# A change to a kernel

A Trainium2 kernel in Tile for eight cores. Each change is traced through the code before it is run; then its result is given, and at the end why.

## The inputs

From the reference program:

~~~python
kernel_name = 'mk_prb_d1_jaxref_r4_8826d1'
_drawn_inputs = setup_float32
def setup_float32(seed: int=0):
    np.random.seed(seed)
    _w = jnp.asarray
    def _L0_attn_setup():
        import jax, jax.numpy as jnp
        import numpy as np
        DT_RANK = 64
        D_STATE = 16
        DIM_INNER = 256
        IN_FEATURES = 256
        def _combine(c1, c2):
            a1, b1 = c1
            a2, b2 = c2
            return (a1 * a2, a2 * b1 + b2)
        key = jax.random.key(0)
        ks = jax.random.split(key, 4)
        B, L = (4, 512)
        x = jax.random.normal(ks[0], (B, L, IN_FEATURES), dtype=jnp.float32)
        W_deltaBC = jax.random.normal(ks[1], (DT_RANK + 2 * D_STATE, IN_FEATURES), dtype=jnp.float32) / np.sqrt(IN_FEATURES)
        W_dt = jax.random.normal(ks[2], (DIM_INNER, DT_RANK), dtype=jnp.float32) / np.sqrt(DT_RANK)
        b_dt = jax.random.normal(ks[3], (DIM_INNER,), dtype=jnp.float32) * 0.01
        A_log = jnp.log(jnp.tile(jnp.arange(1, D_STATE + 1, dtype=jnp.float32), (DIM_INNER, 1)))
        D_param = jnp.ones((DIM_INNER,), dtype=jnp.float32)
        return {'x': x, 'W_deltaBC': W_deltaBC, 'W_dt': W_dt, 'b_dt': b_dt, 'A_log': A_log, 'D_param': D_param}
    _L0_attn_in = _L0_attn_setup()
    def _L0_ffn_setup():
        import jax, jax.numpy as jnp
        import numpy as np
        B, S, H, E, K, F = (4, 512, 256, 8, 128, 1024)
        key = jax.random.key(0)
        k0, k1, k2, k3 = jax.random.split(key, 4)
        sc = lambda d: 1.0 / np.sqrt(d).astype(np.float32)
        return {'x': jax.random.normal(k0, (B, S, H), jnp.float32), 'Wg': jax.random.normal(k1, (E, H), jnp.float32) * sc(H), 'W1': jax.random.normal(k2, (E, H, F), jnp.float32) * sc(H), 'b1': jnp.zeros((E, F), jnp.float32), 'W2': jax.random.normal(k3, (E, F, H), jnp.float32) * sc(F), 'b2': jnp.zeros((E, H), jnp.float32)}
    _L0_ffn_in = _L0_ffn_setup()
    _d = {'L0_attn_x': _L0_attn_in['x'], 'L0_attn_W_deltaBC': _L0_attn_in['W_deltaBC'], 'L0_attn_W_dt': _L0_attn_in['W_dt'], 'L0_attn_b_dt': _L0_attn_in['b_dt'], 'L0_attn_A_log': _L0_attn_in['A_log'], 'L0_attn_D_param': _L0_attn_in['D_param'], 'L0_ffn_Wg': _L0_ffn_in['Wg'], 'L0_ffn_W1': _L0_ffn_in['W1'], 'L0_ffn_b1': _L0_ffn_in['b1'], 'L0_ffn_W2': _L0_ffn_in['W2'], 'L0_ffn_b2': _L0_ffn_in['b2']}
    _x0 = _d['L0_attn_x']
    _d['L0_attn_x'] = jax.random.normal(jax.random.fold_in(jax.random.key(0), 1), (32, 512, 256), dtype=_x0.dtype)
    del _x0
    return _d
def setup_float32(seed=0):
    import zlib
    import numpy as np
    out = dict(_drawn_inputs(seed))
    spreads = {'L0_attn_D_param': (1.0, 0.2), 'L0_ffn_b1': (0.0, 0.8), 'L0_ffn_b2': (0.0, 0.764)}
    factors = {'L0_attn_b_dt': 8.0}
    for name, (base, spread) in spreads.items():
        noise = np.random.default_rng([zlib.crc32(name.encode()), seed]).standard_normal(out[name].shape)
        drawn = base * np.exp(spread * noise) if base else spread * noise
        out[name] = jnp.asarray(drawn.astype(out[name].dtype))
    for name, factor in factors.items():
        out[name] = (out[name] * factor).astype(out[name].dtype)
    return out
def setup_inputs():
    return {k: jnp.asarray(v).astype(jnp.bfloat16) for k, v in setup_float32(0).items()}
~~~

## The kernel

This version passes the check below.

~~~python
import concourse.bass as bass
import concourse.tile as tile
from concourse import mybir
from contextlib import ExitStack
dt = mybir.dt
bf = dt.bfloat16
f32 = dt.float32
u32 = dt.uint32
ALU = mybir.AluOpType
AF = mybir.ActivationFunctionType
ET = mybir.EngineType
NB, L, H = 4, 512, 256
E, KS, F = 8, 128, 1024
NS = 16
NT = NB * L // 128
EPS = 1e-5
LOOK = 14
def input_shard_spec():
    return {"L0_attn_x": (("core_a", "core_b", "hbm"), None, None)}
def kernel(tc, ins, outs):
    nc = tc.nc
    V, S, G, T, D = nc.vector, nc.scalar, nc.gpsimd, nc.tensor, nc.sync
    x_in = ins["L0_attn_x"]
    out = outs[0]
    with ExitStack() as st:
        cp = st.enter_context(tc.tile_pool(name="const", bufs=1))
        rp = st.enter_context(tc.tile_pool(name="rot", bufs=3))
        dp = st.enter_context(tc.tile_pool(name="dr", bufs=1, space=bass.MemoryType.DRAM))
        pb = st.enter_context(tc.tile_pool(name="pb", bufs=4, space=bass.MemoryType.PSUM))
        py = st.enter_context(tc.tile_pool(name="py", bufs=1, space=bass.MemoryType.PSUM))
        pf = st.enter_context(tc.tile_pool(name="pf", bufs=3, space=bass.MemoryType.PSUM))
        def pft(shape, dtype):
            return pf.tile(shape, dtype, name="pf", tag="pf")
        rank = nc.sync.partition_id()
        xt = cp.tile([128, NT, H], bf, name="xt")
        for b in range(NB):
            D.dma_start(out=xt[:, b * 4:(b + 1) * 4, :], in_=x_in[b].rearrange("(j p) h -> p j h", p=128))
        wn = cp.tile([96, H], bf, name="wn")
        S.dma_start(out=wn[:], in_=ins["L0_attn_W_deltaBC"][:, :])
        wg = cp.tile([8, H], bf, name="wg")
        S.dma_start(out=wg[:], in_=ins["L0_ffn_Wg"][:, :])
        wdt = cp.tile([128, 2, 64], bf, name="wdt")
        S.dma_start(out=wdt[:], in_=ins["L0_attn_W_dt"][:, :].rearrange("(t p) r -> p t r", p=128))
        vec = cp.tile([68, 128], bf, name="vec")
        S.dma_start(out=vec[0:2, :], in_=ins["L0_attn_b_dt"][:].rearrange("(t p) -> t p", p=128))
        S.dma_start(out=vec[2:4, :], in_=ins["L0_attn_D_param"][:].rearrange("(t p) -> t p", p=128))
        S.dma_start(out=vec[4:68, :], in_=ins["L0_ffn_b1"][:, :].rearrange("e (t p) -> (e t) p", p=128))
        alog = cp.tile([128, 2, NS], bf, name="alog")
        S.dma_start(out=alog[:], in_=ins["L0_attn_A_log"][:, :].rearrange("(t p) s -> p t s", p=128))
        b2r = cp.tile([1, E, H], bf, name="b2r")
        S.dma_start(out=b2r[:], in_=ins["L0_ffn_b2"][:, :].unsqueeze(0))
        ones = cp.tile([128, 128], bf, name="ones")
        V.memset(ones[:], 1.0)
        idb = cp.tile([128, 128], bf, name="idb")
        G.affine_select(out=idb[:], in_=ones[:], pattern=[[-1, 128]], compare_op=ALU.is_equal, fill=0.0, base=0, channel_multiplier=1)
        idf = cp.tile([128, 128], f32, name="idf")
        V.tensor_copy(out=idf[:], in_=idb[:])
        boff = cp.tile([128, NB, E], f32, name="boff")
        G.iota(boff[:], pattern=[[L, NB], [0, E]], base=0, channel_multiplier=0, allow_small_or_imprecise_dtypes=True)
        rev = cp.tile([128, 128], f32, name="rev")
        G.memset(rev[:], 1.0)
        G.affine_select(out=rev[:], in_=rev[:], pattern=[[1, 128]], compare_op=ALU.is_equal, fill=0.0, base=-127, channel_multiplier=1)
        iotf = rp.tile([128, L], f32, name="iotf", tag="hc", bufs=6)
        G.iota(iotf[:], pattern=[[1, L]], base=0, channel_multiplier=0, allow_small_or_imprecise_dtypes=True)
        ioth = cp.tile([128, L], dt.float16, name="ioth")
        G.tensor_copy(out=ioth[:], in_=iotf[:])
        mhalf = cp.tile([128, 4], f32, name="mhalf")
        V.memset(mhalf[:], -0.5)
        wT = cp.tile([128, 2, 96], bf, name="wT")
        wdT = cp.tile([64, 2, 128], bf, name="wdT")
        wgT = cp.tile([128, 2, 8], bf, name="wgT")
        vecT = cp.tile([128, 68], f32, name="vecT")
        ps = pft([128, 1024], bf)
        for h in range(2):
            T.transpose(ps[:, h * 96:(h + 1) * 96], wn[:, h * 128:(h + 1) * 128], idb[0:96, 0:96])
            T.transpose(ps[0:64, 256 + h * 128:256 + (h + 1) * 128], wdt[:, h, :], idb[:])
            T.transpose(ps[:, 512 + h * 8:512 + (h + 1) * 8], wg[:, h * 128:(h + 1) * 128], idb[0:8, 0:8])
        T.transpose(ps[:, 640:708], vec[:], idb[0:68, 0:68])
        V.tensor_copy(out=wgT[:], in_=ps[:, 512:528].rearrange("p (t c) -> p t c", t=2))
        V.tensor_copy(out=wT[:], in_=ps[:, 0:192].rearrange("p (t c) -> p t c", t=2))
        V.tensor_copy(out=wdT[:], in_=ps[0:64, 256:512].rearrange("p (t c) -> p t c", t=2))
        V.tensor_copy(out=vecT[:], in_=ps[:, 640:708])
        wTd = cp.tile([128, 2, 80], bf, name="wTd")
        V.tensor_copy(out=wTd[:, :, 0:64], in_=wT[:, :, 0:64])
        V.tensor_copy(out=wTd[:, :, 64:80], in_=wT[:, :, 80:96])
        A = cp.tile([128, 2, NS], f32, name="A")
        S.activation(out=A[:], in_=alog[:], func=AF.Exp)
        V.tensor_scalar(out=A[:], in0=A[:], scalar1=-1.0, scalar2=None, op0=ALU.mult)
        dD = cp.tile([128, 2, 128], bf, name="dD")
        for t in range(2):
            V.tensor_scalar(out=dD[:, t, :], in0=idb[:], scalar1=vecT[:, 2 + t:3 + t], scalar2=None, op0=ALU.mult)
        swg = cp.tile([128, 8], f32, name="swg")
        ps = pft([128, 512], f32)
        for h in range(2):
            T.matmul(ps[:, 0:8], lhsT=ones[:], rhs=wgT[:, h, :], start=h == 0, stop=h == 1)
        V.tensor_copy(out=swg[:], in_=ps[:, 0:8])
        st6 = cp.tile([128, NT, 6], f32, name="st6")
        mv = cp.tile([128, NT, 2], f32, name="mv")
        rstd = cp.tile([128, NT], f32, name="rstd")
        xn = [rp.tile([128, 4, H], bf, name="xn", tag="hc", bufs=6) for b in range(NB)]
        xT = rp.tile([128, 2, NB * L], bf, name="xT", tag="w", bufs=3)
        xnT = cp.tile([128, 2, NB * L], bf, name="xnT")
        lg = cp.tile([128, NT, 8], f32, name="lg")
        xnd = dp.tile([NB * L, H], bf, name="xnd")
        def pbt(shape, dtype):
            return pb.tile(shape, dtype, name="bp", tag="bp")
        for b in range(NB):
            for t in range(b * 4, b * 4 + 4):
                V.bn_stats(out=st6[:, t, :], in_=xt[:, t, :])
                V.bn_aggr(out=mv[:, t, :], in_=st6[:, t, :])
            sl = slice(b * 4, b * 4 + 4)
            V.tensor_scalar(out=rstd[:, sl], in0=mv[:, sl, 1], scalar1=EPS, scalar2=None, op0=ALU.add)
            G.tensor_tensor(out=rstd[:, sl], in0=rstd[:, sl], in1=mhalf[:], op=ALU.pow)
            p2 = pft([128, 1024], bf)
            for h in range(2):
                for j in range(4):
                    T.transpose(p2[:, (h * 4 + j) * 128:(h * 4 + j + 1) * 128], xt[:, b * 4 + j, h * 128:(h + 1) * 128], idb[:])
            S.copy(out=xT[:, :, b * L:(b + 1) * L], in_=p2[:].rearrange("p (h l) -> p h l", h=2))
            for t in range(b * 4, b * 4 + 4):
                (V if b == 0 else G).tensor_scalar(out=xn[b][:, t % 4, :], in0=xt[:, t, :], scalar1=mv[:, t, 0:1], scalar2=rstd[:, t:t + 1], op0=ALU.subtract, op1=ALU.mult)
        dlc = rp.tile([80, NB * L], bf, name="dlc", tag="hc", bufs=6)
        Bt = cp.tile([128, NT, NS], f32, name="Bt")
        cdr = dp.tile([16, NB * L], bf, name="cdr")
        delta = cp.tile([128, 2, NB * L], bf, name="delta")
        dx = rp.tile([128, 2, NB * L], bf, name="dx", tag="w", bufs=3)
        dxT = cp.tile([128, NT, H], bf, name="dxT")
        def project(b):
            sl = slice(b * L, (b + 1) * L)
            p1 = pbt([128, 1024], bf)
            for h in range(2):
                for j in range(4):
                    T.transpose(p1[:, (h * 4 + j) * 128:(h * 4 + j + 1) * 128], xn[b][:, j, h * 128:(h + 1) * 128], idb[:])
            S.copy(out=xnT[:, :, sl], in_=p1[:].rearrange("p (h l) -> p h l", h=2))
            p1 = pbt([128, 512], f32)
            for h in range(2):
                T.matmul(p1[0:80, :], lhsT=wTd[:, h, :], rhs=xnT[:, h, sl], start=h == 0, stop=h == 1)
            S.copy(out=dlc[:, sl], in_=p1[0:80, :])
            D.dma_start(out=cdr[:, sl], in_=dlc[64:80, sl])
            for t in range(2):
                p1 = pbt([128, 512], f32)
                T.matmul(p1[:], lhsT=wdT[:, t, :], rhs=dlc[0:64, sl], start=True, stop=True)
                last = S.activation(out=delta[:, t, sl], in_=p1[:], func=AF.Softplus, bias=vecT[:, t:t + 1])
            p1 = pft([128, 512], f32)
            for j in range(4):
                for h in range(2):
                    T.matmul(p1[:, j * NS:(j + 1) * NS], lhsT=xnT[:, h, b * L + j * 128:b * L + (j + 1) * 128], rhs=wT[:, h, 64:80], start=h == 0, stop=h == 1)
            S.copy(out=Bt[:, b * 4:b * 4 + 4, :], in_=p1[:, 0:4 * NS].rearrange("p (t s) -> p t s", t=4))
            (V if b == 0 else G).tensor_tensor(out=dx[:, :, sl], in0=delta[:, :, sl], in1=xnT[:, :, sl], op=ALU.mult)
            p1 = pft([128, 1024], bf)
            for t in range(2):
                for j in range(4):
                    T.transpose(p1[:, (j * 2 + t) * 128:(j * 2 + t + 1) * 128], dx[:, t, b * L + j * 128:b * L + (j + 1) * 128], idb[:])
            S.copy(out=dxT[:, b * 4:(b + 1) * 4, :], in_=p1[:].rearrange("p (j c) -> p j c", j=4))
            return last
        p2 = pft([128, 512], f32)
        for t in range(NT):
            for h in range(2):
                T.matmul(p2[:, t * 8:(t + 1) * 8], lhsT=xT[:, h, t * 128:(t + 1) * 128], rhs=wgT[:, h, :], start=h == 0, stop=h == 1)
        tmp = cp.tile([128, NT, 8], f32, name="tmp1")
        mxe = cp.tile([128, NT], f32, name="mxe")
        V.tensor_tensor(out=tmp[:], in0=mv[:, :, 0:1].to_broadcast([128, NT, 8]), in1=swg[:].unsqueeze(1).to_broadcast([128, NT, 8]), op=ALU.mult)
        V.tensor_tensor(out=lg[:], in0=p2[:, 0:NT * 8].rearrange("p (t s) -> p t s", t=NT), in1=tmp[:], op=ALU.subtract)
        V.tensor_tensor(out=lg[:], in0=lg[:], in1=rstd[:].unsqueeze(2).to_broadcast([128, NT, 8]), op=ALU.mult)
        V.tensor_reduce(out=mxe[:], in_=lg[:], axis=mybir.AxisListType.X, op=ALU.max)
        V.tensor_tensor(out=lg[:], in0=lg[:], in1=mxe[:].unsqueeze(2).to_broadcast([128, NT, 8]), op=ALU.subtract)
        S.activation(out=lg[:], in_=lg[:], func=AF.Exp)
        V.tensor_reduce(out=mxe[:], in_=lg[:], axis=mybir.AxisListType.X, op=ALU.add)
        V.reciprocal(out=mxe[:], in_=mxe[:])
        gt = cp.tile([128, 2, 2, NB, 8], f32, name="gt")
        lv = lg[:].rearrange("p (b g j) e -> p j b g e", b=NB, g=2)
        mx = mxe[:].rearrange("p (b g j) -> p j b g", b=NB, g=2)
        for j in range(2):
            V.tensor_tensor(out=gt[:, j].rearrange("p g b e -> p b g e"), in0=lv[:, j], in1=mx[:, j].unsqueeze(3).to_broadcast([128, NB, 2, 8]), op=ALU.mult)
        gw = [cp.tile([64, 256], f32, name="gw%d" % k) for k in range(2)]
        p1 = pft([128, 512], f32)
        for j in range(2):
            T.transpose(p1[0:64, j * 128:(j + 1) * 128], gt[:, j].rearrange("p g b e -> p (g b e)"), idf[:])
        V.tensor_copy(out=gw[0][:], in_=p1[0:64, 0:256])
        project(0)
        gi = cp.tile([64, 2, KS], f32, name="gi")
        isort = cp.tile([64, KS], u32, name="isort")
        for r in range(16):
            c = slice(r * 8, r * 8 + 8)
            V.max(out=gi[:, 0, c], in_=gw[r % 2][:])
            if r < 15:
                V.match_replace(out=gw[1 - r % 2][:], in_to_replace=gi[:, 0, c], in_values=gw[r % 2][:], imm_value=-1.0)
            V.max_index(out=isort[:, c], in_max=gi[:, 0, c], in_values=gw[r % 2][:])
        last_topk = V.tensor_copy(out=gi[:, 1, :], in_=isort[:])
        sT = cp.tile([128, 2, 64], f32, name="sT")
        p1 = pft([128, 512], f32)
        for k in range(2):
            T.transpose(p1[:, k * 64:(k + 1) * 64], gi[:, k, :], idf[0:64, 0:64])
        V.tensor_copy(out=sT[:], in_=p1[:, 0:128].rearrange("p (k c) -> p k c", k=2))
        p2 = pft([128, 512], f32)
        T.matmul(p2[:, 0:64].rearrange("p (k c) -> p k c", k=2), lhsT=rev[:], rhs=sT[:, :, 32:64], start=True, stop=True)
        gs = cp.tile([128, 32], f32, name="gs")
        first = cp.tile([128, 32], f32, name="first")
        idf_l = cp.tile([128, 32], f32, name="idf_l")
        idg = cp.tile([128, 32], u32, name="idg")
        V.tensor_tensor(out=first[:], in0=sT[:, 0, 0:32], in1=p2[:, 0:32], op=ALU.is_ge)
        V.tensor_tensor(out=gs[:], in0=sT[:, 0, 0:32], in1=p2[:, 0:32], op=ALU.max)
        V.tensor_scalar(out=idf_l[:], in0=p2[:, 32:64], scalar1=256.0, scalar2=None, op0=ALU.add)
        V.tensor_tensor(out=sT[:, 1, 0:32], in0=sT[:, 1, 0:32], in1=idf_l[:], op=ALU.subtract)
        V.tensor_tensor(out=sT[:, 1, 0:32], in0=sT[:, 1, 0:32], in1=first[:], op=ALU.mult)
        V.tensor_tensor(out=idf_l[:], in0=idf_l[:], in1=sT[:, 1, 0:32], op=ALU.add)
        V.tensor_tensor(out=idg[:], in0=idf_l[:], in1=boff[:].rearrange("p b e -> p (b e)"), op=ALU.add)
        for b in range(1, NB):
            last_softplus = project(b)
        for b in range(NB):
            D.dma_start(out=xnd[b * L:(b + 1) * L, :].rearrange("(j p) h -> p j h", p=128), in_=xn[b][:])
        rows, exT, hT, wts, l2p = {}, {}, {}, {}, {}
        oE = cp.tile([128, E, NB, H], bf, name="oE")
        def x_load(e):
            w = rp.tile([128, 4096], bf, name="w", tag="w", bufs=3)
            w1 = w[:, 0:2048].rearrange("p (t f) -> p t f", t=2)
            w2 = w[:, 2048:4096].rearrange("p (t f) -> p t f", t=8)
            D.dma_start(out=w1, in_=ins["L0_ffn_W1"][e].rearrange("(t p) f -> p t f", p=128))
            D.dma_start(out=w2, in_=ins["L0_ffn_W2"][e].rearrange("(t p) f -> p t f", p=128))
            wts[e] = (w1, w2)
            hT[e] = []
        def x_gather(e, b):
            if b == 0:
                rows[e] = rp.tile([128, NB, H], bf, name="rows", tag="rows", bufs=2)
            G.indirect_dma_start(out=rows[e][:, b, :], out_offset=None, in_=xnd[:, :], in_offset=bass.IndirectOffsetOnAxis(ap=idg[:, b * 8 + e:b * 8 + e + 1], axis=0))
        def x_tr(e):
            p1 = pft([128, 1024], bf)
            for h in range(2):
                for b in range(NB):
                    T.transpose(p1[:, (h * 4 + b) * 128:(h * 4 + b + 1) * 128], rows[e][:, b, h * 128:(h + 1) * 128], idb[:])
            x = rp.tile([128, 1024], bf, name="exT", tag="exT", bufs=2)
            S.copy(out=x[:], in_=p1[:])
            exT[e] = x
        def x_l1(e, f):
            w1 = wts[e][0]
            p1 = pft([128, 512], f32)
            for h in range(2):
                T.matmul(p1[:], lhsT=w1[:, h, f * 128:(f + 1) * 128], rhs=exT[e][:, h * 512:(h + 1) * 512], start=h == 0, stop=h == 1)
            ht = rp.tile([128, 512], bf, name="ht", tag="ht", bufs=16)
            S.activation(out=ht[:], in_=p1[:], func=AF.Gelu_apprx_tanh, bias=vecT[:, 4 + e * 8 + f:5 + e * 8 + f])
            hT[e].append(ht)
        def x_l2(e, bb, part):
            w2 = wts[e][1]
            if part == 0:
                l2p[e, bb] = pft([128, 512], f32)
            p1 = l2p[e, bb]
            jobs = [(b, f) for b in range(2) for f in range(9)]
            for b, f in jobs[part * 6:part * 6 + 6]:
                q = p1[:, b * H:(b + 1) * H]
                if f < 8:
                    k = bb * 2 + b
                    T.matmul(q, lhsT=hT[e][f][:, k * 128:(k + 1) * 128], rhs=w2[:, f, :], start=f == 0, stop=False)
                else:
                    T.matmul(q, lhsT=ones[0:1, :], rhs=b2r[0:1, e, :], start=False, stop=True)
            if part == 2:
                S.copy(out=oE[:, e, bb * 2:bb * 2 + 2, :], in_=p1[:].rearrange("p (b h) -> p b h", b=2))
        units = []
        for b in range(NB - 1):
            for q in range(4):
                for t in range(2):
                    for s in range(q * 4, q * 4 + 4):
                        units.append((b, q, t, s))
        for t in range(2):
            for s in range(NS):
                units.append((NB - 1, s // 4, t, s))
        NU = len(units)
        cbt, dgt, av, bpv, hv, hq, yps, yss = {}, {}, {}, {}, {}, {}, {}, {}
        def cload(b, q):
            c = rp.tile([128, 4, L], bf, name="cb", tag="cb", bufs=4)
            D.dma_start(out=c[:], in_=cdr[q * 4:q * 4 + 4, b * L:(b + 1) * L].partition_broadcast(128))
            cbt[b, q] = c
        def diag(b, half, j):
            if j == 0:
                dgt[b, half] = rp.tile([128, 4, 8, 128], bf, name="dg", tag="dg", bufs=2)
            G.affine_select(out=dgt[b, half][:, j], in_=Bt[:, b * 4 + j, half * 8:half * 8 + 8].unsqueeze(2).to_broadcast([128, 8, 128]), pattern=[[0, 8], [-1, 128]], compare_op=ALU.is_equal, fill=0.0, base=0, channel_multiplier=1)
        def expu(i):
            b, q, t, s = units[i]
            a = rp.tile([128, L], bf, name="a", tag="a", bufs=LOOK + 2)
            S.activation(out=a[:], in_=delta[:, t, b * L:(b + 1) * L], func=AF.Exp, scale=A[:, t, s:s + 1])
            av[i] = a
        def bxu(i):
            b, q, t, s = units[i]
            bp = pb.tile([128, 512], f32, name="bp", tag="bp")
            for j in range(4):
                T.matmul(bp[:, j * 128:(j + 1) * 128], lhsT=dxT[:, b * 4 + j, t * 128:(t + 1) * 128], rhs=dgt[b, q // 2][:, j, s % 8, :], start=True, stop=True)
            bpv[i] = bp
        def scanu(i):
            h = rp.tile([128, L], bf, name="h", tag="h", bufs=5)
            V.tensor_tensor_scan(out=h[:], data0=av.pop(i)[:], data1=bpv.pop(i)[:], initial=0.0, op0=ALU.mult, op1=ALU.add)
            hv[i] = h
            b, q, t, s = units[i]
            if s % 4 == 0:
                hq[b, t, q] = rp.tile([128, 4, L], bf, name="hc", tag="hc", bufs=6)
        def on_dve(i):
            return i % 3 == 1 or i >= NU - 3
        def cmul(i):
            b, q, t, s = units[i]
            (V if on_dve(i) else G).tensor_tensor(out=hq[b, t, q][:, s % 4, :], in0=hv.pop(i)[:], in1=cbt[b, q][:, s % 4, :], op=ALU.mult)
        def accum(b, t, q):
            G.dma_start(out=hq[b, t, q][:].rearrange("p s l -> p (s l)"), in_=hq[b, t, q - 1][:].rearrange("p s l -> p (s l)"), accum_op=ALU.add)
        def ystart(b, t):
            y = py.tile([128, 512], f32, name="yp", tag="yp")
            yps[b, t] = y
            T.matmul(y[:].rearrange("p (j c) -> p j c", j=4), lhsT=idb[:], rhs=xt[:, b * 4:b * 4 + 4, t * 128:(t + 1) * 128], start=True, stop=False)
            for j in range(4):
                T.matmul(y[:, j * 128:(j + 1) * 128], lhsT=xnT[:, t, b * L + j * 128:b * L + (j + 1) * 128], rhs=dD[:, t, :], start=False, stop=False)
        def ysum(b, t, q, k, stop=False):
            for j in range(4):
                T.matmul(yps[b, t][:, j * 128:(j + 1) * 128], lhsT=hq[b, t, q][:, k, j * 128:(j + 1) * 128], rhs=idb[:], start=False, stop=stop and j == 3)
        def ydone(b, t):
            ystart(b, t)
            for k in range(4):
                ysum(b, t, 3, k, stop=k == 3)
            if b not in yss:
                yss[b] = cp.tile([128, 4, H], bf, name="yss%d" % b)
            S.copy(out=yss[b][:, :, t * 128:(t + 1) * 128], in_=yps[b, t][:].rearrange("p (j c) -> p j c", j=4))
        PTs, mine, fin = {}, {}, {}
        def build_pt(b, e):
            if e == 0:
                PTs[b] = rp.tile([128, E, L], bf, name="PT", tag="w", bufs=3)
            k = b * 8 + e
            V.tensor_scalar(out=PTs[b][:, e, :], in0=ioth[:], scalar1=idf_l[:, k:k + 1], scalar2=gs[:, k:k + 1], op0=ALU.is_equal, op1=ALU.mult)
        def send(b, m, w, cols):
            rv = dp.tile([8, 128, 4 * w], bf, name="rv%d_%d" % (b, cols))
            with tc.collective(replica_groups=[list(range(8))], shared_outs=[rv[:]], sems=1) as cc:
                (recv,) = cc.sems
                inc = cc.remote_dma_broadcast_einops(rv[:], m, remote_sem=recv, repeat="R p f -> S R p f")
                cc.wait_inc(recv, inc, acquire=[rv[:]])
            ov = out[:, :, :].rearrange("(r b) (j p) h -> b r p j h", r=8, p=128)
            for r in range(8):
                D.dma_start(out=ov[b, r, :, :, cols:cols + w], in_=rv[r].rearrange("p (j c) -> p j c", j=4), cond=rank < 1)
        def scat(b, q, jj, half):
            if jj == 0 and half == 0:
                fin[b, q] = pft([128, 512], f32)
                T.matmul(fin[b, q][:], lhsT=idb[:], rhs=yss[b][:, q * 2:q * 2 + 2, :].rearrange("p j h -> p (j h)"), start=True, stop=False)
            p1 = fin[b, q]
            j = q * 2 + jj
            for e in range(half * 4, half * 4 + 4):
                T.matmul(p1[:, jj * H:(jj + 1) * H], lhsT=PTs[b][:, e, j * 128:(j + 1) * 128], rhs=oE[:, e, b, :], start=False, stop=e == E - 1 and jj == 1)
            if jj == 1 and half == 1:
                if q == 0:
                    mine[b] = rp.tile([128, 4, H], bf, name="mine", tag="mine", bufs=2)
                S.copy(out=mine[b][:, q * 2:q * 2 + 2, :], in_=p1[:].rearrange("p (j h) -> p j h", j=2))
                if q == 1:
                    send(b, mine[b][:].rearrange("p j h -> p (j h)"), H, 0)
        def scat_y(b, t, j):
            for e in range(E):
                T.matmul(yps[b, t][:, j * 128:(j + 1) * 128], lhsT=PTs[b][:, e, j * 128:(j + 1) * 128], rhs=oE[:, e, b, t * 128:(t + 1) * 128], start=False, stop=False)
        def finish_half(b, t):
            m = rp.tile([128, 4, 128], bf, name="mineh", tag="mineh", bufs=2)
            S.copy(out=m[:], in_=yps[b, t][:].rearrange("p (j c) -> p j c", j=4))
            send(b, m[:].rearrange("p j h -> p (j h)"), 128, t * 128)
        sched = {}
        def at(i, f, *a):
            sched.setdefault(i, []).append((f, a))
        def end_of(b, t, q):
            return max(i for i, u in enumerate(units) if u[:3] == (b, q, t))
        def start_of(b, q):
            return min(i for i, u in enumerate(units) if u[:2] == (b, q))
        P, HOLD = 22, 10
        hold = set()
        for m in range(4):
            s0 = m * P + 6
            hold |= set(range(s0, s0 + HOLD))
            for k, e in enumerate((2 * m, 2 * m + 1)):
                if m > 0:
                    at(s0 - 6 if k == 0 else s0 - 4, x_load, e)
                    for b in range(NB):
                        at(s0 - 14 + k * 6 + b, x_gather, e, b)
                at(s0 - 2 + k, x_tr, e)
                for f in range(8):
                    at(s0 + (k * 8 + f) * HOLD // 16, x_l1, e, f)
                for bb in range(2):
                    for part in range(3):
                        at(s0 + HOLD + (k * 2 + bb) * 3 + part, x_l2, e, bb, part)
        ffn_end = 3 * P + 6 + HOLD + 12
        for b in range(NB):
            for half in range(2):
                if (b, half) in ((0, 0), (0, 1)):
                    continue
                s1 = start_of(b, half * 2)
                for j in range(4):
                    at(s1 - 11 + j * 2, diag, b, half, j)
            for q in range(4):
                if b > 0:
                    at(start_of(b, q) - 6, cload, b, q)
        for b in range(NB):
            for t in range(2):
                for q in range(1, 4 if b < NB - 1 else 1):
                    at(end_of(b, t, q) + 3, accum, b, t, q)
                if b < NB - 1:
                    at(end_of(b, t, 3) + 8, ydone, b, t)
        f0 = ffn_end + 1
        for b in range(NB - 1):
            g0 = max(f0 + b * 7, end_of(b, 1, 3) + 9)
            for e in range(E):
                at(g0 - 6 + e // 2, build_pt, b, e)
            for k in range(8):
                at(g0 + k, scat, b, k // 4, k // 2 % 2, k % 2)
        b = NB - 1
        for e in range(E):
            at(103 + e // 2, build_pt, b, e)
        for t in range(2):
            u0 = NU - 32 + t * 16
            y0 = end_of(b - 1, 1, 3) + 9 if t == 0 else NU - 16 + 5
            at(y0, ystart, b, t)
            for j in range(4):
                at(max(y0, 108) + j, scat_y, b, t, j)
            for s in range(NS):
                at(max(y0 + 1 + s // 2, u0 + s + 4, max(y0, 108) + 4 if s == NS - 1 else 0), ysum, b, t, s // 4, s % 4, s == NS - 1)
            at(u0 + NS + 3, finish_half, b, t)
        nexp = 0
        with tc.manual_schedule(engines={ET.Activation, ET.PE, ET.DVE, ET.Pool}):
            for q in range(4):
                cload(0, q)
            x_load(0)
            for j in range(4):
                diag(0, 0, j)
            for j in range(4):
                diag(0, 1, j)
            for b in range(NB):
                x_gather(0, b)
            for i in range(4):
                bxu(i)
            for b in range(NB):
                x_gather(1, b)
            x_load(1)
            with tc.issue_after(last_softplus.ins):
                for nexp in range(LOOK):
                    expu(nexp)
            nexp = LOOK
            for k in range(NU + 30):
                if k < NU:
                    scanu(k)
                    if not on_dve(k):
                        cmul(k)
                if 0 < k <= NU and on_dve(k - 1):
                    cmul(k - 1)
                if 0 < k and k + 3 < NU:
                    bxu(k + 3)
                for f, a in sched.pop(k, []):
                    f(*a)
                if k not in hold or k >= NU:
                    for _ in range(2):
                        if nexp < min(NU, k + 1 + LOOK):
                            expu(nexp)
                            nexp += 1
        assert not sched, sched
~~~

## The check

Each version is built for the chip and then run in the instruction-level simulator with its race detector on. The run must end, and the outputs must be finite and agree with the reference within bounds. A version can fail by a data race, a semaphore race, a deadlock, NaN or inf, wrong values, a read of memory that it has not written, or a refusal by the build. The simulator fills memory that was never written with NaN and refuses most reads of bytes that still belong to an earlier tile. Tile gives a tile its slot at its first write; tiles of one tag take their slots in the order in which the code first writes them, while other ready work may be reordered; a deadlock over slots is found when the kernel is built. The race detector takes semaphore waits and drains, with what follows from them, as order. Queue order serves between TensorE's matmuls and transposes, except in the row-tile case below; on another engine it does not order a compute instruction's write after an earlier compute instruction's read, whatever the distance. It also counts as data races, when nothing orders them, two engines on one PSUM bank and 32-partition quadrant, reads included; two matmuls from different row tiles of one tiling mode into one bank and quadrant; and two Pool instructions in which different Q7 cores both read or both write the same 16 partitions, the cores being counted from each operand's start partition. A wait on an engine's compute instruction covers its earlier compute instructions. Most reads of SBUF or PSUM bytes last written under another tensor's name are refused, padding included.

## Change 1, to the kernel above

~~~diff
--- before.py
+++ after.py
@@ -98,31 +98,35 @@
         mv = cp.tile([128, NT, 2], f32, name="mv")
         rstd = cp.tile([128, NT], f32, name="rstd")
         xn = [rp.tile([128, 4, H], bf, name="xn", tag="hc", bufs=6) for b in range(NB)]
-        xT = rp.tile([128, 2, NB * L], bf, name="xT", tag="w", bufs=3)
+        xT = [rp.tile([128, NB * L], bf, name="xT", tag="w", bufs=6) for h in range(2)]
         xnT = cp.tile([128, 2, NB * L], bf, name="xnT")
         lg = cp.tile([128, NT, 8], f32, name="lg")
         xnd = dp.tile([NB * L, H], bf, name="xnd")
         def pbt(shape, dtype):
             return pb.tile(shape, dtype, name="bp", tag="bp")
+        def normalize(b, eng):
+            for t in range(b * 4, b * 4 + 4):
+                eng.tensor_scalar(out=xn[b][:, t % 4, :], in0=xt[:, t, :], scalar1=mv[:, t, 0:1], scalar2=rstd[:, t:t + 1], op0=ALU.subtract, op1=ALU.mult)
         for b in range(NB):
             for t in range(b * 4, b * 4 + 4):
                 V.bn_stats(out=st6[:, t, :], in_=xt[:, t, :])
                 V.bn_aggr(out=mv[:, t, :], in_=st6[:, t, :])
             sl = slice(b * 4, b * 4 + 4)
             V.tensor_scalar(out=rstd[:, sl], in0=mv[:, sl, 1], scalar1=EPS, scalar2=None, op0=ALU.add)
-            G.tensor_tensor(out=rstd[:, sl], in0=rstd[:, sl], in1=mhalf[:], op=ALU.pow)
+            last_root = G.tensor_tensor(out=rstd[:, sl], in0=rstd[:, sl], in1=mhalf[:], op=ALU.pow)
             p2 = pft([128, 1024], bf)
             for h in range(2):
                 for j in range(4):
                     T.transpose(p2[:, (h * 4 + j) * 128:(h * 4 + j + 1) * 128], xt[:, b * 4 + j, h * 128:(h + 1) * 128], idb[:])
-            S.copy(out=xT[:, :, b * L:(b + 1) * L], in_=p2[:].rearrange("p (h l) -> p h l", h=2))
-            for t in range(b * 4, b * 4 + 4):
-                (V if b == 0 else G).tensor_scalar(out=xn[b][:, t % 4, :], in0=xt[:, t, :], scalar1=mv[:, t, 0:1], scalar2=rstd[:, t:t + 1], op0=ALU.subtract, op1=ALU.mult)
+            for h in range(2):
+                S.copy(out=xT[h][:, b * L:(b + 1) * L], in_=p2[:, h * 512:(h + 1) * 512])
+            if b == 0:
+                normalize(b, V)
         dlc = rp.tile([80, NB * L], bf, name="dlc", tag="hc", bufs=6)
         Bt = cp.tile([128, NT, NS], f32, name="Bt")
         cdr = dp.tile([16, NB * L], bf, name="cdr")
         delta = cp.tile([128, 2, NB * L], bf, name="delta")
-        dx = rp.tile([128, 2, NB * L], bf, name="dx", tag="w", bufs=3)
+        dx = [rp.tile([128, NB * L], bf, name="dx", tag="w", bufs=6) for t in range(2)]
         dxT = cp.tile([128, NT, H], bf, name="dxT")
         def project(b):
             sl = slice(b * L, (b + 1) * L)
@@ -145,17 +149,18 @@
                 for h in range(2):
                     T.matmul(p1[:, j * NS:(j + 1) * NS], lhsT=xnT[:, h, b * L + j * 128:b * L + (j + 1) * 128], rhs=wT[:, h, 64:80], start=h == 0, stop=h == 1)
             S.copy(out=Bt[:, b * 4:b * 4 + 4, :], in_=p1[:, 0:4 * NS].rearrange("p (t s) -> p t s", t=4))
-            (V if b == 0 else G).tensor_tensor(out=dx[:, :, sl], in0=delta[:, :, sl], in1=xnT[:, :, sl], op=ALU.mult)
+            for t in range(2):
+                (V if b == 0 else G).tensor_tensor(out=dx[t][:, sl], in0=delta[:, t, sl], in1=xnT[:, t, sl], op=ALU.mult)
             p1 = pft([128, 1024], bf)
             for t in range(2):
                 for j in range(4):
-                    T.transpose(p1[:, (j * 2 + t) * 128:(j * 2 + t + 1) * 128], dx[:, t, b * L + j * 128:b * L + (j + 1) * 128], idb[:])
+                    T.transpose(p1[:, (j * 2 + t) * 128:(j * 2 + t + 1) * 128], dx[t][:, b * L + j * 128:b * L + (j + 1) * 128], idb[:])
             S.copy(out=dxT[:, b * 4:(b + 1) * 4, :], in_=p1[:].rearrange("p (j c) -> p j c", j=4))
             return last
         p2 = pft([128, 512], f32)
         for t in range(NT):
             for h in range(2):
-                T.matmul(p2[:, t * 8:(t + 1) * 8], lhsT=xT[:, h, t * 128:(t + 1) * 128], rhs=wgT[:, h, :], start=h == 0, stop=h == 1)
+                T.matmul(p2[:, t * 8:(t + 1) * 8], lhsT=xT[h][:, t * 128:(t + 1) * 128], rhs=wgT[:, h, :], start=h == 0, stop=h == 1)
         tmp = cp.tile([128, NT, 8], f32, name="tmp1")
         mxe = cp.tile([128, NT], f32, name="mxe")
         V.tensor_tensor(out=tmp[:], in0=mv[:, :, 0:1].to_broadcast([128, NT, 8]), in1=swg[:].unsqueeze(1).to_broadcast([128, NT, 8]), op=ALU.mult)
@@ -176,6 +181,10 @@
         for j in range(2):
             T.transpose(p1[0:64, j * 128:(j + 1) * 128], gt[:, j].rearrange("p g b e -> p (g b e)"), idf[:])
         V.tensor_copy(out=gw[0][:], in_=p1[0:64, 0:256])
+        with tc.issue_after(last_root.ins):
+            normalize(1, G)
+            normalize(2, G)
+            normalize(3, G)
         project(0)
         gi = cp.tile([64, 2, KS], f32, name="gi")
         isort = cp.tile([64, KS], u32, name="isort")
@@ -210,49 +219,53 @@
             D.dma_start(out=xnd[b * L:(b + 1) * L, :].rearrange("(j p) h -> p j h", p=128), in_=xn[b][:])
         rows, exT, hT, wts, l2p = {}, {}, {}, {}, {}
         oE = cp.tile([128, E, NB, H], bf, name="oE")
-        def x_load(e):
-            w = rp.tile([128, 4096], bf, name="w", tag="w", bufs=3)
-            w1 = w[:, 0:2048].rearrange("p (t f) -> p t f", t=2)
-            w2 = w[:, 2048:4096].rearrange("p (t f) -> p t f", t=8)
-            D.dma_start(out=w1, in_=ins["L0_ffn_W1"][e].rearrange("(t p) f -> p t f", p=128))
-            D.dma_start(out=w2, in_=ins["L0_ffn_W2"][e].rearrange("(t p) f -> p t f", p=128))
-            wts[e] = (w1, w2)
-            hT[e] = []
-        def x_gather(e, b):
+        def ring(name):
+            return rp.tile([128, 2048], bf, name=name, tag="w", bufs=6)
+        def x_load1(n, e):
+            w = ring("w1")[:].rearrange("p (t f) -> p t f", t=2)
+            D.dma_start(out=w, in_=ins["L0_ffn_W1"][e].rearrange("(t p) f -> p t f", p=128))
+            wts[n, e, 0] = w
+            hT[n, e] = []
+        def x_load2(n, e):
+            w = ring("w2")[:].rearrange("p (t f) -> p t f", t=8)
+            D.dma_start(out=w, in_=ins["L0_ffn_W2"][e].rearrange("(t p) f -> p t f", p=128))
+            wts[n, e, 1] = w
+        def x_gather(n, e, b):
             if b == 0:
-                rows[e] = rp.tile([128, NB, H], bf, name="rows", tag="rows", bufs=2)
-            G.indirect_dma_start(out=rows[e][:, b, :], out_offset=None, in_=xnd[:, :], in_offset=bass.IndirectOffsetOnAxis(ap=idg[:, b * 8 + e:b * 8 + e + 1], axis=0))
-        def x_tr(e):
+                rows[n, e] = rp.tile([128, 2, H], bf, name="rows", tag="rows", bufs=4)
+            k = (n // 2 * 2 + b) * 8 + e
+            G.indirect_dma_start(out=rows[n, e][:, b, :], out_offset=None, in_=xnd[:, :], in_offset=bass.IndirectOffsetOnAxis(ap=idg[:, k:k + 1], axis=0))
+        def x_tr(n, e):
             p1 = pft([128, 1024], bf)
-            for h in range(2):
-                for b in range(NB):
-                    T.transpose(p1[:, (h * 4 + b) * 128:(h * 4 + b + 1) * 128], rows[e][:, b, h * 128:(h + 1) * 128], idb[:])
+            for i in range(8):
+                k, h, b = i // 4, i // 2 % 2, i % 2
+                T.transpose(p1[:, i * 128:(i + 1) * 128], rows[n, e + k][:, b, h * 128:(h + 1) * 128], idb[:])
             x = rp.tile([128, 1024], bf, name="exT", tag="exT", bufs=2)
             S.copy(out=x[:], in_=p1[:])
-            exT[e] = x
-        def x_l1(e, f):
-            w1 = wts[e][0]
-            p1 = pft([128, 512], f32)
-            for h in range(2):
-                T.matmul(p1[:], lhsT=w1[:, h, f * 128:(f + 1) * 128], rhs=exT[e][:, h * 512:(h + 1) * 512], start=h == 0, stop=h == 1)
-            ht = rp.tile([128, 512], bf, name="ht", tag="ht", bufs=16)
-            S.activation(out=ht[:], in_=p1[:], func=AF.Gelu_apprx_tanh, bias=vecT[:, 4 + e * 8 + f:5 + e * 8 + f])
-            hT[e].append(ht)
-        def x_l2(e, bb, part):
-            w2 = wts[e][1]
+            for k in range(2):
+                exT[n, e + k] = x[:, k * 512:(k + 1) * 512]
+        def x_l1(n, e, f):
+            if f % 2 == 0:
+                l2p[n, e] = (pft([128, 512], f32), rp.tile([128, 512], bf, name="ht", tag="ht", bufs=16))
+            p1, ht = l2p[n, e]
+            c = slice(f % 2 * 256, f % 2 * 256 + 256)
+            for h in range(2):
+                T.matmul(p1[:, c], lhsT=wts[n, e, 0][:, h, f * 128:(f + 1) * 128], rhs=exT[n, e][:, h * 256:(h + 1) * 256], start=h == 0, stop=h == 1)
+            S.activation(out=ht[:, c], in_=p1[:, c], func=AF.Gelu_apprx_tanh, bias=vecT[:, 4 + e * 8 + f:5 + e * 8 + f])
+            hT[n, e].append(ht[:, c])
+        def x_l2(n, e, part):
             if part == 0:
-                l2p[e, bb] = pft([128, 512], f32)
-            p1 = l2p[e, bb]
+                l2p[n, e] = pft([128, 512], f32)
+            p1 = l2p[n, e]
             jobs = [(b, f) for b in range(2) for f in range(9)]
             for b, f in jobs[part * 6:part * 6 + 6]:
                 q = p1[:, b * H:(b + 1) * H]
                 if f < 8:
-                    k = bb * 2 + b
-                    T.matmul(q, lhsT=hT[e][f][:, k * 128:(k + 1) * 128], rhs=w2[:, f, :], start=f == 0, stop=False)
+                    T.matmul(q, lhsT=hT[n, e][f][:, b * 128:(b + 1) * 128], rhs=wts[n, e, 1][:, f, :], start=f == 0, stop=False)
                 else:
                     T.matmul(q, lhsT=ones[0:1, :], rhs=b2r[0:1, e, :], start=False, stop=True)
             if part == 2:
-                S.copy(out=oE[:, e, bb * 2:bb * 2 + 2, :], in_=p1[:].rearrange("p (b h) -> p b h", b=2))
+                S.copy(out=oE[:, e, n // 2 * 2:n // 2 * 2 + 2, :], in_=p1[:].rearrange("p (b h) -> p b h", b=2))
         units = []
         for b in range(NB - 1):
             for q in range(4):
@@ -291,7 +304,7 @@
             if s % 4 == 0:
                 hq[b, t, q] = rp.tile([128, 4, L], bf, name="hc", tag="hc", bufs=6)
         def on_dve(i):
-            return i % 3 == 1 or i >= NU - 3
+            return i % 9 in (1, 3, 5, 7) if i < 80 else i % 6 == 1 or i >= NU - 3
         def cmul(i):
             b, q, t, s = units[i]
             (V if on_dve(i) else G).tensor_tensor(out=hq[b, t, q][:, s % 4, :], in0=hv.pop(i)[:], in1=cbt[b, q][:, s % 4, :], op=ALU.mult)
@@ -311,14 +324,14 @@
             for k in range(4):
                 ysum(b, t, 3, k, stop=k == 3)
             if b not in yss:
-                yss[b] = cp.tile([128, 4, H], bf, name="yss%d" % b)
+                yss[b] = rp.tile([128, 4, H], bf, name="yss", tag="yss", bufs=2)
             S.copy(out=yss[b][:, :, t * 128:(t + 1) * 128], in_=yps[b, t][:].rearrange("p (j c) -> p j c", j=4))
         PTs, mine, fin = {}, {}, {}
         def build_pt(b, e):
-            if e == 0:
-                PTs[b] = rp.tile([128, E, L], bf, name="PT", tag="w", bufs=3)
+            if e % 4 == 0:
+                PTs[b, e // 4] = rp.tile([128, 4, L], bf, name="PT", tag="PT", bufs=2)
             k = b * 8 + e
-            V.tensor_scalar(out=PTs[b][:, e, :], in0=ioth[:], scalar1=idf_l[:, k:k + 1], scalar2=gs[:, k:k + 1], op0=ALU.is_equal, op1=ALU.mult)
+            V.tensor_scalar(out=PTs[b, e // 4][:, e % 4, :], in0=ioth[:], scalar1=idf_l[:, k:k + 1], scalar2=gs[:, k:k + 1], op0=ALU.is_equal, op1=ALU.mult)
         def send(b, m, w, cols):
             rv = dp.tile([8, 128, 4 * w], bf, name="rv%d_%d" % (b, cols))
             with tc.collective(replica_groups=[list(range(8))], shared_outs=[rv[:]], sems=1) as cc:
@@ -335,7 +348,7 @@
             p1 = fin[b, q]
             j = q * 2 + jj
             for e in range(half * 4, half * 4 + 4):
-                T.matmul(p1[:, jj * H:(jj + 1) * H], lhsT=PTs[b][:, e, j * 128:(j + 1) * 128], rhs=oE[:, e, b, :], start=False, stop=e == E - 1 and jj == 1)
+                T.matmul(p1[:, jj * H:(jj + 1) * H], lhsT=PTs[b, e // 4][:, e % 4, j * 128:(j + 1) * 128], rhs=oE[:, e, b, :], start=False, stop=e == E - 1 and jj == 1)
             if jj == 1 and half == 1:
                 if q == 0:
                     mine[b] = rp.tile([128, 4, H], bf, name="mine", tag="mine", bufs=2)
@@ -344,7 +357,7 @@
                     send(b, mine[b][:].rearrange("p j h -> p (j h)"), H, 0)
         def scat_y(b, t, j):
             for e in range(E):
-                T.matmul(yps[b, t][:, j * 128:(j + 1) * 128], lhsT=PTs[b][:, e, j * 128:(j + 1) * 128], rhs=oE[:, e, b, t * 128:(t + 1) * 128], start=False, stop=False)
+                T.matmul(yps[b, t][:, j * 128:(j + 1) * 128], lhsT=PTs[b, e // 4][:, e % 4, j * 128:(j + 1) * 128], rhs=oE[:, e, b, t * 128:(t + 1) * 128], start=False, stop=False)
         def finish_half(b, t):
             m = rp.tile([128, 4, 128], bf, name="mineh", tag="mineh", bufs=2)
             S.copy(out=m[:], in_=yps[b, t][:].rearrange("p (j c) -> p j c", j=4))
@@ -356,23 +369,30 @@
             return max(i for i, u in enumerate(units) if u[:3] == (b, q, t))
         def start_of(b, q):
             return min(i for i, u in enumerate(units) if u[:2] == (b, q))
-        P, HOLD = 22, 10
+        S0, P, HOLD = 14, 22, 10
         hold = set()
-        for m in range(4):
-            s0 = m * P + 6
+        for n in range(4):
+            s0 = n * P + S0
             hold |= set(range(s0, s0 + HOLD))
-            for k, e in enumerate((2 * m, 2 * m + 1)):
-                if m > 0:
-                    at(s0 - 6 if k == 0 else s0 - 4, x_load, e)
-                    for b in range(NB):
-                        at(s0 - 14 + k * 6 + b, x_gather, e, b)
-                at(s0 - 2 + k, x_tr, e)
+            for k in range(4):
+                e = n % 2 * 4 + k
+                for b in range(2):
+                    at(s0 - (8 if n == 0 else 14) + k * 2 + b, x_gather, n, e, b)
+                if n > 0:
+                    at(s0 - (14, 12, 9, 6)[k], x_load1, n, e)
+                    at(s0 - (3, 0, -3, -6)[k], x_load2, n, e)
+                elif k >= 2:
+                    at(k * 2, x_load1, n, e)
+                if n == 0:
+                    at((8, 10, 18, 22)[k], x_load2, n, e)
                 for f in range(8):
-                    at(s0 + (k * 8 + f) * HOLD // 16, x_l1, e, f)
-                for bb in range(2):
-                    for part in range(3):
-                        at(s0 + HOLD + (k * 2 + bb) * 3 + part, x_l2, e, bb, part)
-        ffn_end = 3 * P + 6 + HOLD + 12
+                    at(s0 + (k * 8 + f) * HOLD // 32, x_l1, n, e, f)
+                for part in range(3):
+                    at(s0 + HOLD + k * 3 + part, x_l2, n, e, part)
+            for k in range(2):
+                at(s0 - 2 + k, x_tr, n, n % 2 * 4 + k * 2)
+        def ffn_end(n):
+            return n * P + S0 + HOLD + 12
         for b in range(NB):
             for half in range(2):
                 if (b, half) in ((0, 0), (0, 1)):
@@ -389,41 +409,36 @@
                     at(end_of(b, t, q) + 3, accum, b, t, q)
                 if b < NB - 1:
                     at(end_of(b, t, 3) + 8, ydone, b, t)
-        f0 = ffn_end + 1
         for b in range(NB - 1):
-            g0 = max(f0 + b * 7, end_of(b, 1, 3) + 9)
+            g0 = max(ffn_end(b // 2 * 2 + 1) + 1, end_of(b, 1, 3) + 9)
             for e in range(E):
-                at(g0 - 6 + e // 2, build_pt, b, e)
+                at(g0 - 8 + e, build_pt, b, e)
             for k in range(8):
                 at(g0 + k, scat, b, k // 4, k // 2 % 2, k % 2)
         b = NB - 1
         for e in range(E):
-            at(103 + e // 2, build_pt, b, e)
+            at(113, build_pt, b, e)
         for t in range(2):
             u0 = NU - 32 + t * 16
             y0 = end_of(b - 1, 1, 3) + 9 if t == 0 else NU - 16 + 5
             at(y0, ystart, b, t)
             for j in range(4):
-                at(max(y0, 108) + j, scat_y, b, t, j)
+                at(max(y0, 114) + j, scat_y, b, t, j)
             for s in range(NS):
-                at(max(y0 + 1 + s // 2, u0 + s + 4, max(y0, 108) + 4 if s == NS - 1 else 0), ysum, b, t, s // 4, s % 4, s == NS - 1)
+                at(max(y0 + 1 + s // 2, u0 + s + 4, max(y0, 114) + 4 if s == NS - 1 else 0), ysum, b, t, s // 4, s % 4, s == NS - 1)
             at(u0 + NS + 3, finish_half, b, t)
         nexp = 0
         with tc.manual_schedule(engines={ET.Activation, ET.PE, ET.DVE, ET.Pool}):
             for q in range(4):
                 cload(0, q)
-            x_load(0)
             for j in range(4):
                 diag(0, 0, j)
             for j in range(4):
                 diag(0, 1, j)
-            for b in range(NB):
-                x_gather(0, b)
             for i in range(4):
                 bxu(i)
-            for b in range(NB):
-                x_gather(1, b)
-            x_load(1)
+            x_load1(0, 0)
+            x_load1(0, 1)
             with tc.issue_after(last_softplus.ins):
                 for nexp in range(LOOK):
                     expu(nexp)
~~~

### Trace

1. Hunks in order.
- `xT`, `dx`: each becomes two [128, 2048] bf tiles on tag `w`, now `bufs=6` (4096 B slots).
- `normalize`: batches 1-3 move after the gate, on Pool, under `issue_after(last_root.ins)`.
- FFN: four rounds `n` (two batches by four experts); `x_load1`/`x_load2` on ring `w`; `rows` four slots; `x_l1` puts two `f` in one `pf` bank; `l2p` is keyed `(n, e)`.
- `on_dve`: a new split of `cmul`.
- `yss`: two rotating slots. `PT`: half tiles on their own tag, `bufs=2`.
- Schedule: S0=14, `ffn_end(n)`, `build_pt` at `g0 - 8 + e`; for b=3 `build_pt` at 113, and 108 becomes 114 in `scat_y` and in the last `ysum`.

2. Normalize and `hc`. Is an `xn` read before it is written, or taken out of slot order? First writes run iotf, xn[0], then xn[1..3] ahead of `project(0)`, then dlc: six tiles, six slots. The rstd and mv reads come after their writers in the code. This closes.

3. Ring `w`. First writes: xT0, xT1, dx0, dx1, w1(0,0), w1(0,1) fill six slots.
- Step 4 w1(0,2) and step 6 w1(0,3) take xT's slots; steps 8 and 10 take dx's. All were last read before the loop.
- `x_l1` for n=0 runs k=0 at 14-16, k=1 at 16-18, k=2 at 19-21, k=3 at 21-23. Then w2(0,2) at 18 and w2(0,3) at 22 replace w1(0,0) and w1(0,1), done at 16 and 18.
- n=1 (s0=36): w1 at 22, 24, 27, 30, against last reads at 21, 23, 26, 29; w2 at 33, 36, 39, 42, against 32, 35, 38, 40.
- Rounds 2 and 3 repeat this 22 steps later. Every writer is later in the code than the readers it displaces.

4. Gathers and indices. `k = (n // 2 * 2 + b) * 8 + e` gives batches 0,1 for n=0,1 and 2,3 for n=2,3. For n=0, gathers are at 6..13; `x_tr` at 12 reads experts 0,1 (6..9), and at 13 experts 2,3, the step-13 gather being inserted earlier. exT columns are k*512 + h*256 + b*128, which `x_l1` reads as `h * 256:(h + 1) * 256` of its 512-wide view. hT is 256 wide and `x_l2` takes `b * 128`. The indices agree.

5. `x_l1` sharing a bank. Does the second `start=True` destroy the first half? It clears written-bits, not data, as the Trainium skill's PSUM page states, and nothing accumulates onto the first half afterwards. ScalarE reading one half beside PE writing the other is the same tile and bank, which Tile serializes. `l2p[n, e]` is replaced by `x_l2` only from s0+10, after the last `x_l1` at s0+9.

6. `pf`, three slots. scat(0) holds a tile during 59..66 beside one `x_l1` tile. The tightest point is step 78: fin[1,1] (76..79), l2p(2,3) (77..79) and `x_tr` make three. They fit from a free pool.

7. `PT`, two half slots. g0 is max(59, 40)=59 for b=0, max(59, 72)=72 for b=1, max(103, 104)=104 for b=2. `build_pt(1, 0)` is at 64, while PTs[0,0] is last read by scat(0) with k=6, at 65. Does this cross? DVE waits at 64 for PE at 65. Before that matmul PE runs `bxu(68)`, whose `bp` slot is freed by `scanu(64)`, ahead of the build on DVE, and `x_l1`, which needs ScalarE only. So each engine's order still permits progress. b=2 builds at 96..103, after 79; b=3 at 113, after scat(2) ends at 111.

8. `yss`: yss[0] is last read at 63 and yss[2] is first written at 99. oE: batches 0,1 are complete at 57, before 59; batches 2,3 at 101, before 104. Both close.

9. Tail, b=3, with NU=128. For t=0: u0 = 96, y0 = 95 + 9 = 104.
- `scat_y` at max(104, 114) + j = 114, 115, 116, 117.
- `ysum` for s=0..14 at the larger of 105 + s//2 and 100 + s, at most 114. For s=15: max(112, 115, 118) = 118.
- `at(u0 + NS + 3, finish_half, b, t)` is 96 + 19 = 115, unchanged.

With 108 the last `ysum` fell at 115 and was inserted before `finish_half`. Now the copy of yps[3,0] comes at 115, before `scat_y` j=2,3 and before the `stop` matmul. The sent half would lack the expert terms for j=2,3 and the product of state 15.

10. The same tile's slot. `py` has `bufs=1`. For t=1, y0 = NU - 16 + 5 = 117, so `ystart(3, 1)` is issued on PE at 117 and its first matmul needs the slot of yps[3,0]. That slot is released only after all its accessors, including `ysum(3, 0, 3, 3, True)` at 118. Could PE run that `ysum` first? `tc.manual_schedule(engines={ET.Activation, ET.PE, ET.DVE, ET.Pool})` holds PE to the written order, so 118 stands behind 117 on the same queue. There is no second `yp` slot. `ystart` waits for a release that needs an instruction behind it: a cycle on one engine. In the version before, the last accesses to yps[3,0] were at 115, ahead of 117.

11. For t=1 alone: `scat_y` 117..120, last `ysum` max(125, 131, 121)=131, `finish_half` 131 after it. That half is ordered properly.

12. Weighing. The early copy at 115 would be a fault, but only in a run. The slot cycle between `ystart(3, 1)` at 117 and the last `ysum` of yps[3,0] at 118 is fixed by the written order and `bufs=1`, and a deadlock over slots is found while building, so it would be met first. The PT crossing in step 7 is not a cycle. The forecast is that the build stops with a deadlock over the `yp` slot.

Verdict before the run: it deadlocks (chance of passing: 3 in 100).

### Result

The version was refused by the build.

~~~text
ValueError: Not enough space for pool "rot" with 143 kb per partition, max_allocated=0 in MemoryType.SB. There was 141.84375 kb per partition left
Pool allocated at kernel.py:33
~~~

## Trying a fix

Pool "rot" asks for 143 kb per partition and 141.84375 kb is left. Slots times bytes, in KiB: hc 24, w 24, rows 4, exT 4, ht 16, cb 16, dg 16, a 16, h 5, mine 4, mineh 2, PT 8, yss 4. The new PT and yss tags set it off; 1.15625 kb must go. The yss lives never meet: first written at 35, 67 and 99, last read at 63, 76 and 108, so one 2 KiB slot serves without a new wait on a send. ht needs all its 16, and mineh saves only 1. The tail that steps 9 and 10 found needs its own mending: the copy of yps[3,0] must follow the stop matmul at 118, and ystart(3, 1) must follow that copy, for py has one slot.

~~~diff
--- before.py
+++ after.py
@@ -325,5 +325,5 @@
                 ysum(b, t, 3, k, stop=k == 3)
             if b not in yss:
-                yss[b] = rp.tile([128, 4, H], bf, name="yss", tag="yss", bufs=2)
+                yss[b] = rp.tile([128, 4, H], bf, name="yss", tag="yss", bufs=1)
             S.copy(out=yss[b][:, :, t * 128:(t + 1) * 128], in_=yps[b, t][:].rearrange("p (j c) -> p j c", j=4))
         PTs, mine, fin = {}, {}, {}
@@ -421,5 +421,5 @@
         for t in range(2):
             u0 = NU - 32 + t * 16
-            y0 = end_of(b - 1, 1, 3) + 9 if t == 0 else NU - 16 + 5
+            y0 = end_of(b - 1, 1, 3) + 9 if t == 0 else NU - 16 + 7
             at(y0, ystart, b, t)
             for j in range(4):
@@ -427,5 +427,5 @@
             for s in range(NS):
                 at(max(y0 + 1 + s // 2, u0 + s + 4, max(y0, 114) + 4 if s == NS - 1 else 0), ysum, b, t, s // 4, s % 4, s == NS - 1)
-            at(u0 + NS + 3, finish_half, b, t)
+            at(max(u0 + NS + 3, max(y0, 114) + 4), finish_half, b, t)
         nexp = 0
         with tc.manual_schedule(engines={ET.Activation, ET.PE, ET.DVE, ET.Pool}):
~~~

The pool falls to 141 kb, under 141.84375. finish_half lands at 118 for t=0, behind the stop matmul inserted earlier in that step, and ystart(3, 1) at 119 finds its release ahead of it; for t=1, 131 stands. The hc reuse at 120 and 124 displaces tiles of states 0 to 7, read well before. The risks left are pf with three slots around steps 78 and 79, and the PT crossing at 64; both close on a recount if slots come from a free pool. Chance of passing: 83 in 100.

The patched version passed the check.

The pass confirms that one `yss` slot brings `rot` within the space, and that the whole patched version builds and computes rightly in the simulator; it was not run on a chip. The two tail edits were never run alone, so the `yp` cycle and early copy stay unproven. The patch cures the shortage. It gives up the second `yss` slot and moves `ystart(3, 1)` two steps later. `mine` with `bufs=1` would also save enough.

## Why change 1 failed

The rule that decides is one of capacity: every tag of a pool keeps all its slots for the whole life of the pool, so without `offset=` disjoint lifetimes save nothing across tags. It follows from the allocator's rule that without `offset=` only tiles of one tag share slots, and the refusal bears it out. Before the change `PT` borrowed slots of tag `w` and `rot` took 134144 B; the `yss%d` tiles lay in `cp`, whose 6144 B returned only half of the 12288 B added.

On a chip. The build refuses this version, so no program exists and nothing reaches a chip.

The trace in hindsight. No step added up the space. Step 1 noted "`PT`: half tiles on their own tag, `bufs=2`" and "`yss`: two rotating slots", and steps 7 and 8 tested order and lifetimes, assuming room.

The printed shapes would have shown it. `const` after the change takes about 66 KiB, and the Trainium skill's SBUF page gives about 208 KiB usable, so about 142 KiB remain for `rot`, less than its slots add up to.

Steps 9 and 10 name two further faults, the early copy and the slot cycle, that no run showed, because space stopped the build first. Their step numbers recount, with one `yp` slot, so the cycle is likely real. The patched version lacks both: the last `ysum` of `yps[3,0]` and then `finish_half` fall at 118, and `ystart(3, 1)` at 119. Step 12 is false in its forecast: it said that the cycle would be met first and that the build would stop with a deadlock over the `yp` slot, and it did not weigh a refusal for space.

To carry over. When a change adds a tag, a slot or a larger tile, or moves tiles between tags or pools, add up slots times bytes for all SBUF pools open together against the SBUF limit before tracing slot order; here 12288 B came in and 6144 B went out.
